# A change to a kernel

A Trainium2 kernel in raw Bass. Each change is traced through the code before it is run; then its result is given, and at the end why.

## The inputs

From the reference program:

~~~python
kernel_name = 'mk_flamingo_gated_d2_seqx_r2_9564f7'
~~~

The reference program's inputs, by name, type and shape:

~~~text
x: float32 [2, 1024, 512]
ctx_512: float32 [2, 2048, 256]
g_xattn: float32 [2]
g_ffn: float32 [2]
L0_xattn_Wk: float32 [512, 512]
L0_xattn_bk: float32 [512]
L0_xattn_Wq: float32 [512, 512]
L0_xattn_bq: float32 [512]
L0_xattn_Wv: float32 [512, 512]
L0_xattn_bv: float32 [512]
L0_xattn_Wck: float32 [256, 512]
L0_xattn_bck: float32 [512]
L0_xattn_Wcq: float32 [512, 512]
L0_xattn_bcq: float32 [512]
L0_xattn_Wcv: float32 [256, 512]
L0_xattn_bcv: float32 [512]
L0_xattn_Wp: float32 [512, 512]
L0_xattn_bp: float32 [512]
L0_ffn_Ws: float32 [512, 8]
L0_ffn_bs: float32 [8]
L0_ffn_W1: float32 [8, 512, 2048]
L0_ffn_b1: float32 [8, 2048]
L0_ffn_W2: float32 [8, 2048, 512]
L0_ffn_b2: float32 [8, 512]
L1_xattn_Wq: float32 [512, 512]
L1_xattn_bq: float32 [512]
L1_xattn_Wk: float32 [256, 512]
L1_xattn_bk: float32 [512]
L1_xattn_Wv: float32 [256, 512]
L1_xattn_bv: float32 [512]
L1_xattn_Wo: float32 [512, 512]
L1_xattn_bo: float32 [512]
L1_ffn_Wr: float32 [512, 8]
L1_ffn_W1: float32 [8, 512, 2048]
L1_ffn_b1: float32 [8, 2048]
L1_ffn_W2: float32 [8, 2048, 512]
L1_ffn_b2: float32 [8, 512]
~~~

## The kernel

This version passes the check below. Parts that the changes do not touch are left out, as marked.

~~~python
from contextlib import ExitStack
import concourse.bass as bass
import numpy as np
from concourse import mybir
F32 = mybir.dt.float32
F32R = mybir.dt.float32r
BF16 = mybir.dt.bfloat16
FP16 = mybir.dt.float16
I32 = mybir.dt.int32
ALU = mybir.AluOpType
ACT = mybir.ActivationFunctionType
AX = mybir.AxisListType
P = 128
B, T, D = 2, 1024, 512
TC, CC = 2048, 256
HEADS, HD = 16, 32
GH = P // HD
NG = HEADS // GH
UNITS = B * NG
BLK = 512
N = B * T
NTILE = N // P
E, F = 8, 2048
FT = F // P
# ... lines 25 to 27 left out
DMA = 16
class Phase:
    def __init__(self, nc, name):
        self.nc, self.name, self.stack, self.sems = nc, name, ExitStack(), []
# ... lines 32 to 34 left out
    def __exit__(self, *what):
        if self.sems and what[0] is None and self.name != "keep":
            numbers = sorted(s.num for s in self.sems)
            runs = [n for n in numbers if n - 1 not in numbers]
            for first, after in zip(runs, runs[1:] + [numbers[-1] + 1]):
                self.nc.all_engine_barrier(
                    sems_to_clear=range(first, max(n for n in numbers if n < after) + 1))
        return self.stack.__exit__(*what)
    def sb(self, name, shape, dtype=F32):
        return self.stack.enter_context(self.nc.sbuf_tensor(f"{self.name}_{name}", shape, dtype))
    def ps(self, name, shape=(P, BLK), dtype=F32):
        return self.stack.enter_context(self.nc.psum_tensor(f"{self.name}_{name}", list(shape), dtype))
# ... lines 47 to 59 stand in the diff
        sloti = ph.sb("sloti", [P, BLK], I32)
        filled, made, loaded, done, ends = (ph.sem(x) for x in ("filled", "made", "loaded", "done", "ends"))
        with nc.Block() as block:
            @block.sync
# ... lines 64 to 69 stand in the diff
                pool.memset(c["onesf"][:, :], 1.0).then_inc(filled, 1)
                pool.memset(c["eps"][:, :], EPS)
                pool.iota(sloti[:, :], pattern=[[1, BLK]], base=0, channel_multiplier=0).then_inc(filled, 1)
                pool.wait_ge(filled, 3)
                pool.affine_select(out=c["ident"][:, :], in_=zero[:, :], compare_op=ALU.not_equal, fill=1.0,
                                   base=0, pattern=[[-1, P]], channel_multiplier=1)
# ... lines 76 to 82 left out
            def _(dve):
                dve.wait_ge(made, 1)
                dve.tensor_copy(c["identr"][:, :], c["ident"][:, :])
                dve.tensor_copy(c["maskq"][:, :], tri[:, 0, :])
                dve.tensor_copy(c["maskk"][:, :], tri[:, 1, :])
                dve.tensor_copy(c["lowerb"][:, :], tri[:, 2, :])
                dve.tensor_copy(c["onesb"][:, :], c["onesf"][:, :])
                dve.tensor_copy(c["slot"][:, :], sloti[:, :]).then_inc(done, 1)
                dve.wait_ge(done, 1)
            @block.scalar
            def _(act):
# ... lines 94 to 317 stand in the diff
BUFS, TOPS, ROWS_DEEP = 2, 4, 10
class Unit:
    def __init__(self, keys, causal, q_src, k_src, v_src, y_dst, row):
        self.keys, self.causal, self.row = keys, causal, row
        self.q_src, self.k_src, self.v_src, self.y_dst = q_src, k_src, v_src, y_dst
class Job:
    def __init__(self, unit, u, qb, first):
        self.unit, self.u, self.qb, self.first = unit, u, qb, first
# ... lines 326 to 331 left out
        self.last = first + self.steps - 1
        self.groups = []
        tails = []
        for t in range(QB // P):
            n = (qb * (QB // P) + t + 1) * P if unit.causal else unit.keys
            self.parts = -(-n // BLK)
            for part in range(self.parts):
                cols = min(BLK, n - part * BLK)
# ... lines 340 to 345 left out
        whole = [kb for kb, n0, masked in self.blocks if not masked]
# ... lines 347 to 353 left out
class Plan:
    def __init__(self, units):
        self.units, self.jobs, n = units, [], 0
# ... lines 357 to 367 left out
        self.turn_at = {m: [] for m in range(-1, n)}
# ... lines 369 to 415 left out
    def place(self, k, m):
# ... lines 417 to 420 left out
        turn = -1 if m < 0 else m + 2
        if self.jobs[j].u >= BUFS:
            turn = max(turn, self.last_of[self.jobs[j].u - BUFS] + 2)
# ... lines 424 to 435 left out
def attention(nc, name, c, units):
    plan = Plan(units)
    jobs, N_STEPS, N_JOBS = plan.jobs, plan.steps, len(plan.jobs)
    KEYS = max(u.keys for u in units)
    RING, SC, DEEP = 3, 3, 5
    ROWS = GH * QB // P
    with Phase(nc, name) as ph:
        KS = [ph.sb(f"keys{b}", [P, GH, KEYS], F32R) for b in range(BUFS)]
        QS = [ph.sb(f"queries{b}", [P, GH, T], F32R) for b in range(BUFS)]
        VS = [ph.sb(f"values{b}", [P, KEYS // P, P]) for b in range(BUFS)]
        KN = [ph.sb(f"keysn{b}", [P, KEYS], F32R) for b in range(BUFS)]
        QN = [ph.sb(f"queriesn{b}", [P, T], F32R) for b in range(BUFS)]
# ... lines 448 to 459 left out
        LEADS = len(plan.groups_at[-1])
# ... lines 461 to 533 left out
                def normalize(j):
                    d = j % DEEP
                    pool.wait_ge(inverted[d], PIECES * (j // DEEP + 1))
                    if j >= DEEP:
                        pool.wait_ge(y_out[d], DMA * (j // DEEP))
                    pool.tensor_tensor(y[d][:, :], both[d][:, 0, :], inv[d][:, :], ALU.mult).then_inc(normed, 1)
# ... lines 540 to 759 left out
    C, TB, J, SLOTS = D // P, BLK // P, T // BLK, 4
# ... lines 761 to 769 left out
        br = ph.sb("br", [P, E])
# ... lines 771 to 775 left out
        xn = [ph.sb(f"xn{s}", [P, D]) for s in range(SLOTS)]
        xT = [ph.sb(f"xT{s}", [P, C, P]) for s in range(2)]
        stats = [ph.sb(f"stats{s}", [P, 6]) for s in range(2)]
        mv = [ph.sb(f"mv{s}", [P, 2]) for s in range(SLOTS)]
        std = [ph.sb(f"std{s}", [P, 1]) for s in range(2)]
        rstd = [ph.sb(f"rstd{s}", [P, 1]) for s in range(2)]
        bank = [ph.ps(f"bank{n}") for n in range(4)]
        turn = [ph.ps(f"turn{n}", (P, C, P)) for n in range(2)]
# ... lines 784 to 897 left out
                def begin(t):
                    dve.wait_ge(product, t + 1)
                    if t == 0:
                        dve.wait_ge(bo_in, DMA)
                    if t >= 2:
                        dve.wait_ge(summed, t - 1)
                    dve.tensor_tensor(tmp[t % 2][:, :], bank[t % 4][:, :], bo[:, :], ALU.add).then_inc(bank_read, 1)
# ... lines 905 to 921 left out
                def normalize(t):
                    dve.wait_ge(rstd_ready, t + 1)
                    if t >= SLOTS:
                        dve.wait_ge(xn_stored[t % SLOTS], DMA * (t // SLOTS))
                        dve.wait_ge(turned, t - SLOTS + 1)
                    dve.tensor_scalar(xn[t % SLOTS][:, :], xnew[t % SLOTS][:, :], mv[t % SLOTS][:, 0:1],
                                      rstd[t % 2][:, :], ALU.subtract, ALU.mult).then_inc(xn_ready, 1)
# ... lines 929 to 953 left out
    def __init__(self, ph):
        self.raw, self.high, self.low = (ph.sb(n, [P, self.SLOTS, self.PART * BLK], t)
                                         for n, t in (("raw", F32), ("high", F32R), ("low", F32R)))
        self.raw_in = [ph.sem(f"raw_in{n}") for n in range(self.SLOTS)]
        self.high_made, self.low_made = ph.sem("high_made"), ph.sem("low_made")
# ... lines 959 to 965 left out
        prob, pos, part, less = (ph.sb(x, [P, NTILE, E]) for x in ("prob", "pos", "part", "less"))
# ... lines 967 to 991 left out
            ph.sem(x) for x in ("chain", "counted", "summed", "expd", "hot_ready", "hot_act", "hot_used", "numbered",
                                "digits_set", "max_off", "placed", "recs_set", "gap_set"))
# ... lines 994 to 999 left out
            def _(pool):
                pool.iota(digit[:, :, :], pattern=[[1, WAYS - 1], [0, E]], base=1, channel_multiplier=0).then_inc(numbered, 1)
                pool.wait_ge(numbered, 1)
                for n in range(ROUNDS):
                    pool.tensor_scalar(digits[:, n, :, :], digit[:, :, :], float(WAYS ** (ROUNDS - 1 - n)), None, ALU.mult
                                       ).then_inc(digits_set, 1)
                pool.iota(tok[:, 0, :], pattern=[[0, NTILE]], base=0, channel_multiplier=1)
                pool.iota(tok[:, 1, :], pattern=[[1, NTILE]], base=0, channel_multiplier=0).then_inc(numbered, 1)
            @block.sync
            def _(sp):
                for m in range(ring.SLOTS):
                    sp.dma_start(ring.raw[:, m, :].rearrange("p (t n) -> p t n", n=BLK),
                                 w1[0:1, :, m * BLK:(m + 1) * BLK].rearrange("e (t p) n -> p (e t) n", p=P)
                                 ).then_inc(ring.raw_in[m], DMA)
# ... lines 1014 to 1128 left out
                        dve.tensor_tensor(hot[:, e, 0:n, :], c["slot"][:, 0:P].unsqueeze(1).to_broadcast([P, n, P]),
                                          place[:, 0:n, e].unsqueeze(2).to_broadcast([P, n, P]), ALU.is_equal
                                          ).then_inc(hot_ready, 1)
# ... lines 1132 to 1138 left out
def experts(nc, name, c, xn, acc, index, weight, k, w1, b1, w2, b2, gelu, ring):
    ST, C = k // P, D // P
    UP = 2 if ST > 2 else 4
# ... lines 1142 to 1144 left out
    RING, GF = ring.SLOTS, 2 * BLK // k
    AHEAD = RING - 1
    TURNS = {HALF + 1: range(0, C // 2), HALF + 2: range(C // 2, C)}
    with Phase(nc, name) as ph:
        raw, wH, wL = ring.raw, ring.high, ring.low
# ... lines 1150 to 1155 left out
        xH = ph.sb("xH", [P, C, k], F32R)
        xL = ph.sb("xL", [P, C, k], F32R)
# ... lines 1158 to 1165 left out
        turn = [ph.ps(f"turn{n}") for n in range(2)]
# ... lines 1167 to 1171 left out
        raw_in, high_made, low_made = ring.raw_in, ring.high_made, ring.low_made
        gathered, scattered = (c["keep"].sem(f"{name}_{x}") for x in ("gathered", "scattered"))
# ... lines 1174 to 1181 left out
        with nc.Block() as block:
# ... lines 1183 to 1195 left out
                def body(e, last):
                    for m in range(RING, CHUNKS):
                        load(e, m)
                        if m == HALF + 1:
                            sp.wait_ge(down_read, e * ST + ST)
                            sp.dma_start(b2b[:, :], b2[bass.ds(e, 1), :].rearrange("e n -> (e n)")
                                         .partition_broadcast(P)).then_inc(b2_in, DMA)
                    if not last:
                        for m in range(RING):
                            load(e + 1, m)
# ... lines 1206 to 1231 left out
            def _(pe):
                def turn_tokens(e, chs=range(C)):
                    pe.wait_ge(gathered, e * (ST * DMA) + ST * DMA)
                    for ch in chs:
                        pe.wait_ge(xT_ready, e * C + (ch + 1))
                        for st in range(ST):
                            mm = pe.transpose(turn[ch % 2][:, st * P:(st + 1) * P], xg[:, st, ch * P:(ch + 1) * P],
                                              c["ident"][:, :])
                        mm.then_inc(turned, 1)
                def body(e, last):
                    pe.wait_ge(xT_ready, e * C + (C + 2))
                    for m in range(CHUNKS):
# ... lines 1244 to 1261 left out
                        for st in range(ST):
                            if m == HALF:
                                pe.wait_ge(down_read, e * ST + (st + 1))
                            for f in range(PART):
                                ft = (m - HALF) * PART + f
                                cols = slice(f * BLK, (f + 1) * BLK)
                                for n, (h, w) in enumerate(((hH, high), (hH, low), (hL, high))):
                                    mm = pe.matmul(down[st][:, :], h[:, ft, st * P:(st + 1) * P], w[:, cols],
# ... lines 1270 to 1280 left out
            def _(act):
# ... lines 1282 to 1284 left out
                def split_high(e, m):
                    act.wait_ge(raw_in[m % RING], e * (CHUNKS // RING * DMA) + (m // RING + 1) * DMA)
# ... lines 1287 to 1292 left out
                    act.activation(wH[:, m % RING, :], raw[:, m % RING, :], ACT.Copy).then_inc(high_made, 1)
                def turned_high(e, chs=range(C), first=False):
                    for ch in chs:
                        act.wait_ge(turned, e * C + (ch + 1))
                        if ch == 0 and not first:
                            act.wait_ge(raised, e * FT)
                        act.activation(xH[:, ch, :], turn[ch % 2][:, 0:k], ACT.Copy).then_inc(x_high, 1)
                def body(e, last):
                    for m in range(CHUNKS):
                        if m in TURNS and not last:
                            turned_high(e + 1, TURNS[m])
                        split = ahead(e, m, last)
                        if split[0] is not None:
                            split_high(*split)
                        for ft in range(m * PART, (m + 1) * PART) if m < HALF else ():
                            act.wait_ge(raised, e * FT + (ft + 1))
                            act.wait_ge(h_ready, e * FT + (ft + 1))
                            for out in (hf[:, ft % GF, :], hH[:, ft, :]):
                                op = act.activation(out, up[ft % UP][:, 0:k], gelu,
                                                    bias=b1T[:, bass.ds(e * FT + ft, 1)])
# ... lines 1313 to 1317 left out
            def _(dve):
                dve.sem_inc(xT_ready, 2)
                dve.sem_inc(down_read, ST)
                dve.sem_inc(low_made, RING)
                dve.sem_inc(h_ready, GF)
# ... lines 1323 to 1327 left out
                def split_low(e, m):
                    dve.wait_ge(high_made, e * CHUNKS + (m + 1))
                    dve.tensor_tensor(wL[:, m % RING, :], raw[:, m % RING, :], wH[:, m % RING, :].bitcast(F32),
                                      ALU.subtract).then_inc(low_made, 1)
                def turned_low(e, chs=range(C)):
                    for ch in chs:
                        dve.wait_ge(x_high, e * C + (ch + 1))
                        dve.tensor_tensor(xL[:, ch, :], turn[ch % 2][:, 0:k], xH[:, ch, :].bitcast(F32),
                                          ALU.subtract).then_inc(xT_ready, 1)
                def body(e, last):
                    for m in range(CHUNKS):
                        if m in TURNS and not last:
                            turned_low(e + 1, TURNS[m])
                        split = ahead(e, m, last)
# ... lines 1342 to 1349 left out
                        for ft in range(m * PART, (m + 1) * PART) if m < HALF else ():
                            dve.wait_ge(gelued, e * FT + (ft + 1 + UP))
                            dve.tensor_tensor(hL[:, ft, :], hf[:, ft % GF, :], hH[:, ft, :].bitcast(F32),
                                              ALU.subtract).then_inc(h_ready, 1)
# ... lines 1354 to 1357 left out
                    for st in range(ST):
                        dve.wait_ge(summed, e * ST + (st + 2))
                        dve.tensor_tensor(tmp[:, st % 2, :], down[st][:, :], b2b[:, :], ALU.add
                                          ).then_inc(down_read, 1)
                        dve.wait_ge(down_read, e * ST + (st + 1 + ST))
# ... lines 1363 to 1371 left out
def program(nc, x, ctx_512, g_xattn, g_ffn, L0_xattn_Wk, L0_xattn_bk, L0_xattn_Wq, L0_xattn_bq, L0_xattn_Wv,
# ... lines 1373 to 1377 left out
    ctx = ctx_512.rearrange("b t d -> (b t) d")
    out = out.rearrange("b t d -> (b t) d")
    def scratch(name, *shape):
        return nc.dram_tensor(name, shape, F32).ap()
    queries, keys, cross_queries = (scratch(f"l0_{n}", UNITS, P, 2, T) for n in ("queries", "keys", "cross_queries"))
    values = scratch("l0_values", UNITS, T, P)
    cross_keys, l1_keys = (scratch(f"{n}_cross_keys", UNITS, P, 2, TC) for n in ("l0", "l1"))
    cross_values, l1_values = (scratch(f"{n}_cross_values", UNITS, TC, P) for n in ("l0", "l1"))
    l1_queries = scratch("l1_queries", UNITS, P, 2, T)
    y_self, y_cross, y1 = (scratch(n, UNITS, P, T) for n in ("l0_y_self", "l0_y_cross", "l1_y"))
# ... lines 1388 to 1403 stand in the diff
                                Unit(TC, False, cross_queries, cross_keys, cross_values, y_cross, u))])
        out_stage(nc, "out0", c, (y_self, y_cross), L0_xattn_Wp, L0_xattn_bp, c["tanhg"][:, 0:1], x, x1, xn1,
                  L0_ffn_Ws, L0_ffn_bs, logits)
        with Phase(nc, "ring0") as ph:
            ring = WeightRing(ph)
# ... lines 1409 to 1415 stand in the diff
        with Phase(nc, "ring1") as ph:
            ring = WeightRing(ph)
            route(nc, "route1", c, logits, k1, c["tanhg"][:, 3:4], index[1], weight[1], ring, L1_ffn_W1)
            experts(nc, "ffn1", c, xn3, out, index[1], weight[1], k1, L1_ffn_W1, L1_ffn_b1, L1_ffn_W2,
                    L1_ffn_b2, ACT.Gelu, ring)
INPUTS = ['x', 'ctx_512', 'g_xattn', 'g_ffn', 'L0_xattn_Wk', 'L0_xattn_bk', 'L0_xattn_Wq', 'L0_xattn_bq',
          'L0_xattn_Wv', 'L0_xattn_bv', 'L0_xattn_Wck', 'L0_xattn_bck', 'L0_xattn_Wcq', 'L0_xattn_bcq',
          'L0_xattn_Wcv', 'L0_xattn_bcv', 'L0_xattn_Wp', 'L0_xattn_bp', 'L0_ffn_Ws', 'L0_ffn_bs', 'L0_ffn_W1',
          'L0_ffn_b1', 'L0_ffn_W2', 'L0_ffn_b2', 'L1_xattn_Wq', 'L1_xattn_bq', 'L1_xattn_Wk', 'L1_xattn_bk',
          'L1_xattn_Wv', 'L1_xattn_bv', 'L1_xattn_Wo', 'L1_xattn_bo', 'L1_ffn_Wr', 'L1_ffn_W1', 'L1_ffn_b1',
          'L1_ffn_W2', 'L1_ffn_b2']
def kernel(**inputs):
# ... lines 1428 to 1433 left out
    for name in INPUTS:
        a = _np.ascontiguousarray(inputs[name])
        arrays[f"in_{name}_dram"] = a
        args.append(nc.dram_tensor(f"in_{name}_dram", a.shape, _mybir.dt.from_np(a.dtype),
                                   kind="ExternalInput").ap())
    args.append(nc.dram_tensor("out_0_dram", (B, T, D), _mybir.dt.float32, kind="ExternalOutput").ap())
# ... lines 1440 to 1442 left out
~~~

## The check

Each version is built for the chip and then run in the instruction-level simulator with its race detector on. The run must end, and the outputs must be finite and agree with the reference within bounds. A version can fail by a data race, a semaphore race, a deadlock, NaN or inf, wrong values, a read of memory that it has not written, or a refusal by the build. The simulator fills memory that was never written with NaN and refuses most reads of bytes that still belong to an earlier tile.

## Change 1, to the kernel above

~~~diff
--- before.py
+++ after.py
@@ -47,13 +47,15 @@
     def sem(self, name):
         self.sems.append(self.stack.enter_context(self.nc.semaphore(f"{self.name}_{name}")))
         return self.sems[-1]
-def constants(nc, keep, g_xattn, g_ffn):
+def constants(keep):
     c = {"keep": keep}
     for name, shape, dtype in (("ident", [P, P], F32), ("identr", [P, P], F32R), ("onesf", [P, P], F32),
                                ("onesb", [P, P], BF16), ("lowerb", [P, P], BF16), ("maskq", [P, P], F32R),
                                ("maskk", [P, P], F32R), ("gates", [P, 4], F32), ("tanhg", [P, 4], F32),
                                ("slot", [P, BLK], FP16), ("eps", [P, 1], F32)):
         c[name] = keep.sb(name, shape, dtype)
+    return c
+def set_constants(nc, c, g_xattn, g_ffn, st, early):
     with Phase(nc, "const") as ph:
         zero = ph.sb("zero", [P, P])
         tri = ph.sb("tri", [P, 3, P])
@@ -64,6 +66,7 @@
             def _(sp):
                 sp.dma_start(c["gates"][:, 0:2], g_xattn.partition_broadcast(P)).then_inc(loaded, DMA)
                 sp.dma_start(c["gates"][:, 2:4], g_ffn.partition_broadcast(P)).then_inc(loaded, DMA)
+                st.begin(sp, early)
             @block.gpsimd
             def _(pool):
                 pool.memset(zero[:, :], 0.0).then_inc(filled, 1)
@@ -94,224 +97,297 @@
                 act.wait_ge(loaded, 2 * DMA)
                 act.activation(c["tanhg"][:, :], c["gates"][:, :], ACT.Tanh).then_inc(ends, 1)
                 act.wait_ge(ends, 1)
-    return c
-def project(nc, name, c, src, tokens, width, norm, rows_out, cols_out):
-    C, NT, J = width // P, BLK // P, tokens // BLK
-    units = 4 * (len(rows_out) + len(cols_out))
-    n_rows = 4 * len(rows_out)
+class Source:
+    def __init__(self, src, tokens, width, norm, rows_out, cols_out, mixed):
+        self.src, self.tokens, self.width, self.norm = src, tokens, width, norm
+        self.outs = [(w, bias, dst, True) for w, bias, dst in rows_out] + [(w, bias, dst, False) for w, bias, dst in cols_out]
+        self.C = width // P
+        if mixed:
+            half = len(self.outs) // 2
+            self.units = [(n, t) for r in range(half) for t in range(4) for n in (r, half + r)]
+        else:
+            self.units = [(n, t) for n in range(len(self.outs)) for t in range(4)]
+        self.blocks = [(b, j) for b in range(B) for j in range(tokens // BLK)]
+class Blocks:
+    def __init__(self, sources, order):
+        nexts = [0] * len(sources)
+        self.at = []
+        for s in order:
+            self.at.append((s,) + sources[s].blocks[nexts[s]])
+            nexts[s] += 1
+        self.units, self.chunks, self.norms = [0], [0], [0]
+        for s, _, _ in self.at:
+            self.units.append(self.units[-1] + len(sources[s].units))
+            self.chunks.append(self.chunks[-1] + sources[s].C)
+            self.norms.append(self.norms[-1] + sources[s].norm)
+        self.rows, self.cols, rows, cols = {}, {}, 0, 0
+        for g, (s, _, _) in enumerate(self.at):
+            for k, (n, _) in enumerate(sources[s].units):
+                if sources[s].outs[n][3]:
+                    self.rows[g, k], rows = rows, rows + 1
+                else:
+                    self.cols[g, k], cols = cols, cols + 1
+        self.n_rows, self.n_cols = rows, cols
+class Projections:
     RING = 4
-    PAIRS = B * J // 2
-    NORM_AT = 2 if units > 4 else 0
-    TURN_AT = max(units // 2, 3)
-    with Phase(nc, name) as ph:
-        raw = ph.sb("raw", [P, 2, C, D])
-        wH, wL = ([ph.sb(f"w{part}{n}", [P, C, D], F32R) for n in range(units // 4)] for part in "HL")
-        br = ph.sb("br", [P, max(1, len(rows_out)), 4])
-        bc = ph.sb("bc", [P, max(1, len(cols_out)), D])
-        xin = ph.sb("xin", [P, NT, width])
-        xn = ph.sb("xn", [P, NT, width]) if norm else xin
-        xH, xL = ([ph.sb(f"x{part}{n}", [P, C, BLK], F32R) for n in range(2)] for part in "HL")
-        stats = ph.sb("stats", [P, NT, 6])
-        mv = ph.sb("mv", [P, NT, 2])
-        std = ph.sb("std", [P, NT])
-        rstd = ph.sb("rstd", [P, NT])
-        high = ph.sb("high", [P, RING, BLK], F32R)
-        lowp = ph.sb("lowp", [P, RING, BLK], F32R)
-        vout = ph.sb("vout", [P, RING, BLK])
-        bank = [ph.ps(f"bank{n}") for n in range(RING)]
-        turn = [ph.ps(f"turn{n}") for n in range(2)]
-        (biases, w_high, w_low, x_used, normed, var_ready, std_ready, turned, x_high, xT_ready, product,
-         split_high, evacuated, chain, stats_ready, x_asked) = (
-            ph.sem(x) for x in ("biases", "w_high", "w_low", "x_used", "normed", "var_ready",
-                                "std_ready", "turned", "x_high", "xT_ready", "product", "split_high",
-                                "evacuated", "chain", "stats_ready", "x_asked"))
-        raw_in = [ph.sem(f"raw_in{n}") for n in range(2)]
-        x_in = c["keep"].sem(f"{name}_x_in")
-        stored = [ph.sem(f"stored{n}") for n in range(RING)]
-        stores = [2 if k < n_rows else 1 for k in range(units)]
-        before = [sum(stores[q] for q in range(k % RING, k, RING)) for k in range(units)]
-        whole = [sum(stores[q] for q in range(s, units, RING)) for s in range(RING)]
-        def loop(eng, body):
-            with eng.Fori(0, PAIRS - 1) as i:
-                for par in range(2):
-                    body(i * 2 + par, par, False)
-            for par in range(2):
-                body(2 * PAIRS - 2 + par, par, par == 1)
-        with nc.Block() as block:
-            @block.sync
-            def _(sp):
-                for s in range(RING):
-                    sp.sem_inc(stored[s], 1)
-                for n, (w, bias, _) in enumerate(rows_out + cols_out):
+    def __init__(self, nc, ph, c, name, sources, order, slots):
+        self.nc, self.name, self.sources, self.slots = nc, name, sources, slots
+        self.plan = Blocks(sources, order)
+        width = max(s.width for s in sources)
+        self.C = width // P
+        self.NT = BLK // P
+        self.weights = [(s, n) for s, source in enumerate(sources) for n in range(len(source.outs))]
+        self.raw = ph.sb("raw", [P, 2 * self.C, D])
+        self.wH, self.wL = ({(s, n): ph.sb(f"w{part}{s}{n}", [P, sources[s].C, D], F32R) for s, n in self.weights}
+                            for part in "HL")
+        self.bias = {(s, n): ph.sb(f"bias{s}{n}", [P, 4 if sources[s].outs[n][3] else D]) for s, n in self.weights}
+        self.xin = [ph.sb(f"xin{n}", [P, self.NT, width]) for n in range(slots)]
+        self.raw_in = {w: c["keep"].sem(f"{name}_raw_in{w[0]}{w[1]}") for w in self.weights}
+        self.bias_in = [ph.sem(f"bias_in{s}") for s in range(len(sources))]
+        self.first_in = ph.sem("first_in")
+        self.x_in = c["keep"].sem(f"{name}_x_in")
+    def raw_of(self, w):
+        s, n = w
+        C = self.sources[s].C
+        at = n % (2 * self.C // C) * C
+        return self.raw[:, at:at + C, :]
+    def begin(self, sp, early):
+        self.load_x(sp, 0, self.first_in)
+        for w in early:
+            self.load_weight(sp, w)
+        for w in self.weights:
+            self.load_bias(sp, w)
+    def load_x(self, eng, g, signal):
+        s, b, j = self.plan.at[g]
+        source = self.sources[s]
+        row = b * source.tokens + j * BLK
+        eng.dma_start(self.xin[g % self.slots][:, :, 0:source.width],
+                      source.src[row:row + BLK, :].rearrange("(t p) d -> p t d", p=P)).then_inc(signal, DMA)
+    def load_weight(self, eng, w):
+        eng.dma_start(self.raw_of(w), self.sources[w[0]].outs[w[1]][0].rearrange("(c p) n -> p c n", p=P)
+                      ).then_inc(self.raw_in[w], DMA)
+    def load_bias(self, eng, w):
+        _, bias, _, rows = self.sources[w[0]].outs[w[1]]
+        if rows:
+            with self.nc.allow_non_contiguous_dma(reason="512 biases, once"):
+                eng.dma_start(self.bias[w][:, :], bias.rearrange("(m p) -> p m", p=P)).then_inc(self.bias_in[w[0]], DMA)
+        else:
+            eng.dma_start(self.bias[w][:, :], bias.partition_broadcast(P)).then_inc(self.bias_in[w[0]], DMA)
+def project(nc, ph, c, st, splits, early, begun):
+    plan, sources, weights, RING, NT = st.plan, st.sources, st.weights, st.RING, st.NT
+    G = len(plan.at)
+    xH, xL = ([ph.sb(f"x{part}{n}", [P, st.C, BLK], F32R) for n in range(2)] for part in "HL")
+    stats = ph.sb("stats", [P, NT, 6])
+    mv = ph.sb("mv", [P, NT, 2])
+    std = ph.sb("std", [P, NT])
+    rstd = ph.sb("rstd", [P, NT])
+    high = ph.sb("high", [P, RING, BLK], F32R)
+    lowp = ph.sb("lowp", [P, RING, BLK], F32R)
+    vout = ph.sb("vout", [P, RING, BLK]) if plan.n_cols else None
+    bank = [ph.ps(f"bank{n}") for n in range(RING)]
+    turn = [ph.ps(f"turn{n}") for n in range(2)]
+    (w_high, w_low, normed, var_ready, std_ready, turned, x_high, xT_ready, product, split_high, evacuated, chain) = (
+        ph.sem(x) for x in ("w_high", "w_low", "normed", "var_ready", "std_ready", "turned", "x_high", "xT_ready",
+                            "product", "split_high", "evacuated", "chain"))
+    row_out = [ph.sem(f"row_out{n}") for n in range(RING)]
+    col_out = [ph.sem(f"col_out{n}") for n in range(RING)]
+    rank = {w: i for i, w in enumerate(sorted(weights, key=lambda w: splits[w]))}
+    def split_at(g, k):
+        return [w for w in sorted(weights, key=rank.get) if splits[w] == (g, k)]
+    def norm_at(g):
+        return (3, 5) if len(sources[plan.at[g][0]].units) > 4 else (0, 0)
+    def turn_at(g):
+        return max(len(sources[plan.at[g][0]].units) // 2, 3)
+    with nc.Block() as block:
+        @block.sync
+        def _(sp):
+            if not begun:
+                st.begin(sp, early)
+            for g, (s, b, j) in enumerate(plan.at):
+                for k, (n, t) in enumerate(sources[s].units):
+                    dst = sources[s].outs[n][2]
+                    sp.wait_ge(evacuated, plan.units[g] + k + 1)
+                    if (g, k) in plan.rows:
+                        r = plan.rows[g, k] % RING
+                        for half, part in ((0, high), (1, lowp)):
+                            sp.dma_start(dst[b * NG + t, :, half, j * BLK:(j + 1) * BLK], part[:, r, :].bitcast(F32)
+                                         ).then_inc(row_out[r], DMA)
+                    else:
+                        v = plan.cols[g, k] % RING
+                        sp.dma_start(dst[b * NG:(b + 1) * NG, j * BLK + t * P:j * BLK + (t + 1) * P, :]
+                                     .rearrange("g p f -> p g f"),
+                                     vout[:, v, :].rearrange("p (g f) -> p g f", f=P)).then_inc(col_out[v], DMA)
+            for n in range(RING):
+                sp.wait_ge(row_out[n], 2 * DMA * len(range(n, plan.n_rows, RING)))
+                if plan.n_cols:
+                    sp.wait_ge(col_out[n], DMA * len(range(n, plan.n_cols, RING)))
+        @block.gpsimd
+        def _(pool):
+            held = {}
+            for w in weights:
+                room = (w[1] % (2 * st.C // sources[w[0]].C)) * sources[w[0]].C // st.C
+                held[w] = [x for x in weights if rank[x] < rank[w] and
+                           (x[1] % (2 * st.C // sources[x[0]].C)) * sources[x[0]].C // st.C == room]
+            waiting = [w for w in sorted(weights, key=rank.get) if w not in early]
+            def load_weights(g):
+                while waiting and splits[waiting[0]][0] <= g:
+                    w = waiting.pop(0)
+                    if held[w]:
+                        pool.wait_ge(w_low, max(rank[x] for x in held[w]) + 1)
+                    st.load_weight(pool, w)
+            for g in range(1, G):
+                if g >= st.slots:
+                    pool.wait_ge(turned, plan.chunks[g - st.slots + 1])
+                st.load_x(pool, g, st.x_in)
+                load_weights(g)
+        @block.tensor
+        def _(pe):
+            def turn_tokens(g):
+                s, slot = plan.at[g][0], g % st.slots
+                if sources[s].norm:
+                    pe.wait_ge(normed, plan.norms[g + 1])
+                elif g:
+                    pe.wait_ge(st.x_in, DMA * g)
+                else:
+                    pe.wait_ge(st.first_in, DMA)
+                for ch in range(sources[s].C):
+                    n = plan.chunks[g] + ch
                     if n >= 2:
-                        sp.wait_ge(w_low, n - 1)
-                    sp.dma_start(raw[:, n % 2, :, :], w.rearrange("(c p) n -> p c n", p=P)).then_inc(raw_in[n % 2], DMA)
-                    if n < len(rows_out):
-                        with nc.allow_non_contiguous_dma(reason="512 biases, once"):
-                            sp.dma_start(br[:, n, :], bias.rearrange("(m p) -> p m", p=P)).then_inc(biases, DMA)
+                        pe.wait_ge(xT_ready, n - 1)
+                    for t in range(NT):
+                        mm = pe.transpose(turn[n % 2][:, t * P:(t + 1) * P], st.xin[slot][:, t, ch * P:(ch + 1) * P],
+                                          c["ident"][:, :])
+                    mm.then_inc(turned, 1)
+            turn_tokens(0)
+            for g, (s, _, _) in enumerate(plan.at):
+                C = sources[s].C
+                pe.wait_ge(xT_ready, plan.chunks[g + 1])
+                for k, (n, t) in enumerate(sources[s].units):
+                    if k == turn_at(g) and g + 1 < G:
+                        turn_tokens(g + 1)
+                    u = plan.units[g] + k
+                    pe.wait_ge(w_low, rank[s, n] + 1)
+                    if u >= RING:
+                        pe.wait_ge(evacuated, u - RING + 1)
+                    part = slice(t * P, (t + 1) * P)
+                    i = 0
+                    for ch in range(C):
+                        for w, x in ((st.wH, xH), (st.wH, xL), (st.wL, xH)):
+                            w, x = w[s, n][:, ch, :], x[g % 2][:, ch, :]
+                            if (g, k) in plan.rows:
+                                mm = pe.matmul(bank[u % RING][:, :], w[:, part], x, start=i == 0, stop=i == 3 * C - 1)
+                            else:
+                                mm = pe.matmul(bank[u % RING][:, :], x[:, part], w, start=i == 0, stop=i == 3 * C - 1)
+                            i += 1
+                    mm.then_inc(product, 1)
+        @block.scalar
+        def _(act):
+            def deviation(g):
+                if sources[plan.at[g][0]].norm:
+                    act.wait_ge(var_ready, plan.norms[g + 1])
+                    act.activation(std[:, :], mv[:, :, 1], ACT.Sqrt, bias=c["eps"][:, :]).then_inc(std_ready, 1)
+            def turned_high(g):
+                for ch in range(sources[plan.at[g][0]].C):
+                    n = plan.chunks[g] + ch
+                    act.wait_ge(turned, n + 1)
+                    if g >= 2 and ch == 0:
+                        act.wait_ge(product, plan.units[g - 1])
+                    act.activation(xH[g % 2][:, ch, :], turn[n % 2][:, :], ACT.Copy).then_inc(x_high, 1)
+            def split(w):
+                act.wait_ge(st.raw_in[w], DMA)
+                act.activation(st.wH[w][:, :, :], st.raw_of(w), ACT.Copy).then_inc(w_high, 1)
+            deviation(0)
+            for w in split_at(-1, 0):
+                split(w)
+            turned_high(0)
+            for s in range(len(sources)):
+                act.wait_ge(st.bias_in[s], DMA * len(sources[s].outs))
+            for g, (s, _, _) in enumerate(plan.at):
+                for k, (n, t) in enumerate(sources[s].units):
+                    if k == norm_at(g)[0] and g + 1 < G:
+                        deviation(g + 1)
+                    if k == turn_at(g) and g + 1 < G:
+                        turned_high(g + 1)
+                    for w in split_at(g, k):
+                        split(w)
+                    if (g, k) not in plan.rows:
+                        continue
+                    u, r = plan.units[g] + k, plan.rows[g, k]
+                    act.wait_ge(product, u + 1)
+                    if r >= RING:
+                        act.wait_ge(row_out[r % RING], 2 * DMA * (r // RING))
+                    act.activation(high[:, r % RING, :], bank[u % RING][:, :], ACT.Identity,
+                                   bias=st.bias[s, n][:, t:t + 1]).then_inc(split_high, 1)
+        @block.vector
+        def _(dve):
+            def measure(g):
+                s, slot = plan.at[g][0], g % st.slots
+                if not sources[s].norm:
+                    return
+                x, i = st.xin[slot], plan.norms[g]
+                if g:
+                    dve.wait_ge(st.x_in, DMA * g)
+                else:
+                    dve.wait_ge(st.first_in, DMA)
+                for t in range(NT):
+                    op = dve.bn_stats(stats[:, t, :], x[:, t, :])
+                op.then_inc(chain, 1)
+                dve.wait_ge(chain, 2 * i + 1)
+                for t in range(NT):
+                    op = dve.bn_aggr(mv[:, t, :], stats[:, t, :])
+                op.then_inc(var_ready, 1)
+            def normalize(g):
+                s, slot = plan.at[g][0], g % st.slots
+                if not sources[s].norm:
+                    return
+                x, i = st.xin[slot], plan.norms[g]
+                dve.wait_ge(std_ready, i + 1)
+                dve.reciprocal(rstd[:, :], std[:, :]).then_inc(chain, 1)
+                dve.wait_ge(chain, 2 * i + 2)
+                for t in range(NT):
+                    op = dve.tensor_scalar(x[:, t, :], x[:, t, :], mv[:, t, 0:1], rstd[:, t:t + 1], ALU.subtract, ALU.mult)
+                op.then_inc(normed, 1)
+            def turned_low(g):
+                for ch in range(sources[plan.at[g][0]].C):
+                    n = plan.chunks[g] + ch
+                    dve.wait_ge(x_high, n + 1)
+                    dve.tensor_tensor(xL[g % 2][:, ch, :], turn[n % 2][:, :], xH[g % 2][:, ch, :].bitcast(F32),
+                                      ALU.subtract).then_inc(xT_ready, 1)
+            def split(w):
+                dve.wait_ge(w_high, rank[w] + 1)
+                dve.tensor_tensor(st.wL[w][:, :, :], st.raw_of(w), st.wH[w][:, :, :].bitcast(F32), ALU.subtract
+                                  ).then_inc(w_low, 1)
+            measure(0)
+            normalize(0)
+            for w in split_at(-1, 0):
+                split(w)
+            turned_low(0)
+            for s in range(len(sources)):
+                dve.wait_ge(st.bias_in[s], DMA * len(sources[s].outs))
+            for g, (s, _, _) in enumerate(plan.at):
+                for k, (n, t) in enumerate(sources[s].units):
+                    if k == norm_at(g)[0] and g + 1 < G:
+                        measure(g + 1)
+                    if k == norm_at(g)[1] and g + 1 < G:
+                        normalize(g + 1)
+                    if k == turn_at(g) and g + 1 < G:
+                        turned_low(g + 1)
+                    for w in split_at(g, k):
+                        split(w)
+                    u = plan.units[g] + k
+                    if (g, k) in plan.rows:
+                        r = plan.rows[g, k]
+                        dve.wait_ge(split_high, r + 1)
+                        dve.scalar_tensor_tensor(out=lowp[:, r % RING, :], in0=bank[u % RING][:, :],
+                                                 scalar=st.bias[s, n][:, t:t + 1], in1=high[:, r % RING, :].bitcast(F32),
+                                                 op0=ALU.add, op1=ALU.subtract).then_inc(evacuated, 1)
                     else:
-                        sp.dma_start(bc[:, n - len(rows_out), :], bias.partition_broadcast(P)).then_inc(biases, DMA)
-                with sp.Fori(0, B) as b:
-                    with sp.Fori(0, J) as j:
-                        i = b * J + j
-                        for k in range(units):
-                            sp.wait_ge(evacuated, i * units + (RING + k + 1))
-                            s = k % RING
-                            if k < n_rows:
-                                dst = rows_out[k // 4][2]
-                                for half, part in ((0, high), (1, lowp)):
-                                    sp.dma_start(dst[bass.ds(b * NG + k % 4, 1), :, half, bass.ds(j * BLK, BLK)]
-                                                 .rearrange("u p n -> (u p) n"),
-                                                 part[:, s, :].bitcast(F32)).then_inc(stored[s], DMA)
-                            else:
-                                n, t = (k - n_rows) // 4, k % 4
-                                dst = cols_out[n][2]
-                                sp.dma_start(dst[bass.ds(b * NG, NG), bass.ds(j * BLK + t * P, P), :]
-                                             .rearrange("g p f -> p g f"),
-                                             vout[:, s, :].rearrange("p (g f) -> p g f", f=P)
-                                             ).then_inc(stored[s], DMA)
-                for s in range(RING):
-                    sp.wait_ge(stored[s], DMA * whole[s] * B * J + 1)
-            @block.gpsimd
-            def _(pool):
-                pool.dma_start(xin[:, :, :], src[0:BLK, :].rearrange("(t p) d -> p t d", p=P)).then_inc(x_in, DMA)
-                with pool.Fori(1, B * J) as i:
-                    pool.wait_ge(x_used, i)
-                    pool.sem_inc(x_asked, 1)
-                    pool.dma_start(xin[:, :, :], src[bass.ds(i * BLK, BLK), :].rearrange("(t p) d -> p t d", p=P)
-                                   ).then_inc(x_in, DMA)
-            @block.tensor
-            def _(pe):
-                def turn_tokens(i):
-                    pe.wait_ge(normed, i + 1)
-                    for ch in range(C):
-                        pe.wait_ge(xT_ready, i * C + (ch + 1))
-                        for t in range(NT):
-                            mm = pe.transpose(turn[ch % 2][:, t * P:(t + 1) * P], xn[:, t, ch * P:(ch + 1) * P],
-                                              c["ident"][:, :])
-                        mm.then_inc(turned, 1)
-                def body(i, par, last):
-                    pe.wait_ge(xT_ready, i * C + (C + 2))
-                    for k in range(units):
-                        if k == TURN_AT and not last:
-                            turn_tokens(i + 1)
-                        if k % 4 == 0:
-                            pe.wait_ge(w_low, k // 4 + 1)
-                        pe.wait_ge(evacuated, i * units + (k + 1))
-                        t = k % 4
-                        part = slice(t * P, (t + 1) * P)
-                        n = 0
-                        for ch in range(C):
-                            for w, x in ((wH, xH), (wH, xL), (wL, xH)):
-                                w, x = w[k // 4][:, ch, :], x[par][:, ch, :]
-                                if k < n_rows:
-                                    w = w[:, part]
-                                    mm = pe.matmul(bank[k % RING][:, :], w, x, start=n == 0, stop=n == 3 * C - 1)
-                                else:
-                                    x = x[:, part]
-                                    mm = pe.matmul(bank[k % RING][:, :], x, w, start=n == 0, stop=n == 3 * C - 1)
-                                n += 1
-                        mm.then_inc(product, 1)
-                pe.sem_inc(product, 1)
-                turn_tokens(0)
-                loop(pe, body)
-            @block.scalar
-            def _(act):
-                def deviation(i):
-                    if norm:
-                        act.wait_ge(var_ready, i + 1)
-                        act.activation(std[:, :], mv[:, :, 1], ACT.Sqrt, bias=c["eps"][:, :]).then_inc(std_ready, 1)
-                def turned_high(i, par, first=False):
-                    for ch in range(C):
-                        act.wait_ge(turned, i * C + (ch + 1))
-                        if not first and ch == 0:
-                            act.wait_ge(product, (i - 1) * units + 1)
-                        act.activation(xH[par][:, ch, :], turn[ch % 2][:, :], ACT.Copy).then_inc(x_high, 1)
-                def body(i, par, last):
-                    for k in range(units):
-                        if k == NORM_AT and not last:
-                            deviation(i + 1)
-                        if k == TURN_AT and not last:
-                            turned_high(i + 1, 1 - par)
-                        if k >= n_rows:
-                            continue
-                        act.wait_ge(product, i * units + (k + 2))
-                        act.wait_ge(stored[k % RING], i * (DMA * whole[k % RING]) + (DMA * before[k] + 1))
-                        act.activation(high[:, k % RING, :], bank[k % RING][:, :], ACT.Identity,
-                                       bias=br[:, k // 4, k % 4:k % 4 + 1]).then_inc(split_high, 1)
-                deviation(0)
-                for n in range(units // 4):
-                    act.wait_ge(raw_in[n % 2], DMA * (n // 2 + 1))
-                    act.activation(wH[n][:, :, :], raw[:, n % 2, :, :], ACT.Copy).then_inc(w_high, 1)
-                    if n == 0:
-                        turned_high(0, 0, True)
-                act.wait_ge(biases, DMA * (units // 4))
-                loop(act, body)
-            @block.vector
-            def _(dve):
-                dve.sem_inc(evacuated, RING)
-                dve.sem_inc(xT_ready, 2)
-                links = 2 if norm else 0
-                def prepare(i, first=False):
-                    dve.wait_ge(x_in, i * DMA + DMA)
-                    if norm:
-                        for t in range(NT):
-                            op = dve.bn_stats(stats[:, t, :], xin[:, t, :])
-                        op.then_inc(chain, 1)
-                        dve.wait_ge(chain, i * links + 1)
-                        dve.sem_inc(stats_ready, 1)
-                        for t in range(NT):
-                            op = dve.bn_aggr(mv[:, t, :], stats[:, t, :])
-                        op.then_inc(var_ready, 1)
-                        dve.wait_ge(std_ready, i + 1)
-                        dve.reciprocal(rstd[:, :], std[:, :]).then_inc(chain, 1)
-                        dve.wait_ge(chain, i * links + 2)
-                        if not first:
-                            dve.wait_ge(turned, i * C)
-                        for t in range(NT):
-                            op = dve.tensor_scalar(xn[:, t, :], xin[:, t, :], mv[:, t, 0:1], rstd[:, t:t + 1],
-                                                   ALU.subtract, ALU.mult)
-                        op.then_inc(normed, 1)
-                        dve.wait_ge(normed, i + 1)
-                        dve.sem_inc(x_used, 1)
-                    else:
-                        dve.sem_inc(normed, 1)
-                def turned_low(i, par):
-                    for ch in range(C):
-                        dve.wait_ge(x_high, i * C + (ch + 1))
-                        dve.tensor_tensor(xL[par][:, ch, :], turn[ch % 2][:, :], xH[par][:, ch, :].bitcast(F32),
-                                          ALU.subtract).then_inc(xT_ready, 1)
-                    if not norm:
-                        dve.sem_inc(x_used, 1)
-                def body(i, par, last):
-                    rows = 0
-                    for k in range(units):
-                        if k == NORM_AT and not last:
-                            prepare(i + 1)
-                        if k == TURN_AT and not last:
-                            turned_low(i + 1, 1 - par)
-                        s = k % RING
-                        if k < n_rows:
-                            rows += 1
-                            dve.wait_ge(split_high, i * n_rows + rows)
-                            dve.scalar_tensor_tensor(out=lowp[:, s, :], in0=bank[s][:, :],
-                                                     scalar=br[:, k // 4, k % 4:k % 4 + 1],
-                                                     in1=high[:, s, :].bitcast(F32), op0=ALU.add,
-                                                     op1=ALU.subtract).then_inc(evacuated, 1)
-                        else:
-                            dve.wait_ge(product, i * units + (k + 2))
-                            dve.wait_ge(stored[s], i * (DMA * whole[s]) + (DMA * before[k] + 1))
-                            dve.tensor_tensor(vout[:, s, :], bank[s][:, :], bc[:, (k - n_rows) // 4, :],
-                                              ALU.add).then_inc(evacuated, 1)
-                prepare(0, True)
-                for n in range(units // 4):
-                    dve.wait_ge(w_high, n + 1)
-                    dve.tensor_tensor(wL[n][:, :, :], raw[:, n % 2, :, :], wH[n][:, :, :].bitcast(F32),
-                                      ALU.subtract).then_inc(w_low, 1)
-                    if n == 0:
-                        turned_low(0, 0)
-                dve.wait_ge(biases, DMA * (units // 4))
-                loop(dve, body)
+                        v = plan.cols[g, k]
+                        dve.wait_ge(product, u + 1)
+                        if v >= RING:
+                            dve.wait_ge(col_out[v % RING], DMA * (v // RING))
+                        dve.tensor_tensor(vout[:, v % RING, :], bank[u % RING][:, :], st.bias[s, n][:, :], ALU.add
+                                          ).then_inc(evacuated, 1)
 QB = 256
 STEP = 2
 LEAD = 4
@@ -1388,16 +1464,22 @@
     x1, xn1, xn3 = scratch("x1", N, D), scratch("xn1", N, D), scratch("xn3", N, D)
     k0, k1 = N // E, 2 * N // E
     with Phase(nc, "keep") as keep:
-        c = constants(nc, keep, g_xattn, g_ffn)
+        c = constants(keep)
         logits = keep.sb("logits", [P, NTILE, E])
         index = [keep.sb(f"index{n}", [P, E, k // P], I32) for n, k in enumerate((k0, k1))]
         weight = [keep.sb(f"weight{n}", [P, E, k // P]) for n, k in enumerate((k0, k1))]
-        project(nc, "proj0", c, x, T, D, True,
-                [(L0_xattn_Wq, L0_xattn_bq, queries), (L0_xattn_Wk, L0_xattn_bk, keys),
-                 (L0_xattn_Wcq, L0_xattn_bcq, cross_queries)], [(L0_xattn_Wv, L0_xattn_bv, values)])
-        project(nc, "projc", c, ctx, TC, CC, False,
-                [(L0_xattn_Wck, L0_xattn_bck, cross_keys), (L1_xattn_Wk, L1_xattn_bk, l1_keys)],
-                [(L0_xattn_Wcv, L0_xattn_bcv, cross_values), (L1_xattn_Wv, L1_xattn_bv, l1_values)])
+        with Phase(nc, "proj") as ph:
+            context = Source(ctx, TC, CC, False,
+                             [(L0_xattn_Wck, L0_xattn_bck, cross_keys), (L1_xattn_Wk, L1_xattn_bk, l1_keys)],
+                             [(L0_xattn_Wcv, L0_xattn_bcv, cross_values), (L1_xattn_Wv, L1_xattn_bv, l1_values)], True)
+            tokens = Source(x, T, D, True,
+                            [(L0_xattn_Wq, L0_xattn_bq, queries), (L0_xattn_Wk, L0_xattn_bk, keys),
+                             (L0_xattn_Wcq, L0_xattn_bcq, cross_queries)], [(L0_xattn_Wv, L0_xattn_bv, values)], False)
+            st = Projections(nc, ph, c, "proj", [context, tokens], [0, 1, 0, 0, 1, 0, 0, 1, 0, 0, 1, 0], 1)
+            early = [(0, 0), (0, 2), (0, 1), (0, 3)]
+            set_constants(nc, c, g_xattn, g_ffn, st, early)
+            project(nc, ph, c, st, {(0, 0): (-1, 0), (0, 2): (-1, 0), (0, 1): (0, 3), (0, 3): (0, 4), (1, 0): (0, 12),
+                                    (1, 1): (1, 1), (1, 2): (1, 4), (1, 3): (1, 8)}, early, True)
         attention(nc, "attn0", c,
                   [unit for u in range(UNITS)
                    for unit in (Unit(T, True, queries, keys, values, y_self, u),
@@ -1409,7 +1491,10 @@
             route(nc, "route0", c, logits, k0, c["tanhg"][:, 2:3], index[0], weight[0], ring, L0_ffn_W1)
             experts(nc, "ffn0", c, xn1, x1, index[0], weight[0], k0, L0_ffn_W1, L0_ffn_b1, L0_ffn_W2,
                     L0_ffn_b2, ACT.Gelu_apprx_tanh, ring)
-        project(nc, "proj1", c, x1, T, D, True, [(L1_xattn_Wq, L1_xattn_bq, l1_queries)], [])
+        with Phase(nc, "proj1") as ph:
+            tokens = Source(x1, T, D, True, [(L1_xattn_Wq, L1_xattn_bq, l1_queries)], [], False)
+            st = Projections(nc, ph, c, "proj1", [tokens], [0, 0, 0, 0], 2)
+            project(nc, ph, c, st, {(0, 0): (-1, 0)}, [(0, 0)], False)
         attention(nc, "attn1", c, [Unit(TC, False, l1_queries, l1_keys, l1_values, y1, u) for u in range(UNITS)])
         out_stage(nc, "out1", c, (y1,), L1_xattn_Wo, L1_xattn_bo, c["tanhg"][:, 1:2], x1, out, xn3,
                   L1_ffn_Wr, None, logits)
~~~

### Trace

1. The diff, hunk by hunk.
   - `constants` only allocates. `set_constants` fills, and its SP block also runs `st.begin`: `xin[0]` on `first_in`, early weights on `raw_in`, biases on `bias_in`.
   - `Source`, `Blocks` and `Projections` are new: block order, cumulative `units`/`chunks`/`norms`, buffers `raw`, `wH`, `wL`, `bias`, `xin[slots]`, and keep semaphores `raw_in` and `x_in`.
   - `project` is rewritten with static loops: `xH`/`xL`, `high`/`lowp`/`vout` rings of 4, four `bank` and two `turn` PSUM tiles, and semaphores `row_out`, `col_out` and others.
   - `program` calls it as `proj` (12 blocks, slots 1) and as `proj1` (4 blocks, slots 2).

2. Is there room in `proj`? Context `wH`/`wL` take 8 × 4 = 32 KiB, token ones 8 × 8 = 64, `raw` 16, column biases 3 × 2 = 6, `xin` 8, `xH`/`xL` 32, and the rings 24. That makes 182 KiB, plus a few KiB of `keep`, against about 208. PSUM uses six banks. It fits.

3. Does the order match the blocks? `[0,1,0,0,1,0,0,1,0,0,1,0]` has eight 0s (2 × 2048/512) and four 1s (2 × 1024/512). `chunks` runs 0,2,6,8,10,14 and so on, `units` 0,16,32. Rows are 8·8 + 4·12 = 112 and columns 8·8 + 4·4 = 80, which the final SP waits use.

4. Can a load overwrite `raw` while it is being split? Ranks are (0,0)=0, (0,2)=1, (0,1)=2, (0,3)=3, then (1,0) to (1,3)=4..7. Context n=0,1 share the first half of `raw` and n=2,3 the second. At g=1 Pool waits `w_low` 3 for (1,0), 4 for (1,1), 5 for (1,2) and 6 for (1,3). `w_low` comes from DVE after `w_high`, so both readers are finished. Closed.

5. Do those Pool waits deadlock? `w_low` 5 comes from the split at (0,12) and 6 from the split at (1,1). Neither needs x block 2, which Pool loads afterwards. Block 2 is first needed at g=1, k=8. The split of (1,3) at (1,8) needs the load released by `w_low` 6. PE uses n=1 of the tokens at k=4, n=2 at 8 and n=3 at 12, while the splits stand at k=1, 4 and 8. No cycle.

6. Does block 1 get normalized in time? At g=0, k=3 DVE runs `measure(1)` after `x_in` ≥ 16. Pool issues that load after `turned` ≥ chunks[1]=2. ACT at k=3 waits `var_ready` 1, and DVE at k=5 waits `std_ready` 1. `chain` values are 1 and 2. PE at k=8 waits `normed` 1. In-place normalization follows `bn_stats` behind DVE's own wait on `chain`, and PE reads only after `normed`. Closed.

7. Are `turn`, `xH` and banks safe? PE before chunk n waits `xT_ready` ≥ n-1, meaning chunk n-2 has been read by ACT and then DVE. ACT for g≥2 waits `product` ≥ `units[g-1]`, so block g-2's matmuls are done. Unit u waits `evacuated` ≥ u-3, and for a row `evacuated` follows `split_high`, so ACT and DVE do not share a bank in time. All reads of PSUM are by ACT or DVE and writes to it by PE. Closed.

8. Are output slots safe? For row r=4 ACT waits `row_out[0]` ≥ 32, both stores of row 0. Row 4's stores on that semaphore are issued only after `evacuated`, hence after the wait. The last row, 111, waits on slot 3 for 32·27. Columns are alike, with 16 per store. No two rows' increments mix here.

9. Does anything break at the `const` phase exit? Only `filled`, `made`, `loaded`, `done` and `ends` are cleared. `first_in`, `bias_in` and `raw_in` live outside it, and their DMAs target tensors allocated outside it. Bias waits use the full total of 4·16 per source. Closed.

10. Can two x loads share `x_in` in `proj`? With slots=1, load g waits `turned` ≥ `chunks[g]`. The transposes of block g-1 ran only after `x_in` ≥ 16·(g-1), directly on PE or through DVE and `normed`. Load g-1 had landed, so one load at most is in flight.

11. The same question in `proj1`, where slots=2 and C=4, with `chunks` 0,4,8,12,16. Pool's code is `if g >= st.slots: pool.wait_ge(turned, plan.chunks[g - st.slots + 1])`. At g=1 there is no wait, and `load_x(pool, 1, st.x_in)` goes out at once. At g=2 the wait is `turned` ≥ chunks[1]=4. Those four come from block 0, which used `first_in` and `normed` 1. Nothing in that chain reads `x_in`, so load 2 can be issued while load 1 is unfinished. Both increment `x_in` by 16.

12. Who waits in that window? DVE's `measure(1)` at g=0, k=0 has `dve.wait_ge(st.x_in, DMA * g)`, that is 16. Does another wait order it before load 2? `measure(1)` comes after `turned_low(0)`, but Pool's release needs only `turned` 4, which PE gives before DVE ends that step. Load 2 does not wait for `measure(1)`. The value 16 can therefore be met by increments of load 2 mixed with those of load 1. The Trainium skill's DMA page warns of exactly this: two DMAs in flight on one semaphore can fill the count before the earlier one has landed, and one queue does not order completions.

13. The middle trip: at g=3 Pool waits `turned` ≥ 8, block 1, which needs `x_in` ≥ 16 only. Load 2 may still be in flight, and `measure(2)` waits for 32. The fault recurs. If load 1 were behind, `bn_stats` would read unfinished bytes of `xin[1]`. The slots themselves are distinct, so the first thing wrong is the ambiguous wait.

14. Other operands of `proj1`: `vout` is None with no columns and no line touches it; `(g, k) in plan.rows` always holds. `split_at(-1, 0)` gives the single weight, loaded early on SP. Nothing further.

15. Weighing: the `proj` call closes on every count traced. In `proj1` the shared `x_in` with two loads in flight leaves the wait of 16 open to different increments. Under usual timing the values would come out right, since load 1 starts much earlier, so wrong numbers are unlikely. A race detector that follows semaphore increments should object to `x_in`. The forecast is a semaphore race, with the doubt resting on how strictly increments of one Pool queue are judged.

Verdict before the run: it fails with a semaphore race (chance of passing: 33 in 100).

### Result

The version failed with a semaphore race.

~~~text
SemaphoreRace: DVE (I-25344) waits for semaphore $249 keep_proj1_x_in >= 16, which can be met by Pool (I-24909) (incremented it to 16) and also by Pool (I-24911) (incremented it to 32): on hardware the wait may pass after either.
~~~

## Trying a fix

Steps 11 to 13 found it: `keep_proj1_x_in` is `st.x_in`, Pool's I-24909 and I-24911 are loads 1 and 2, and DVE's I-25344 is the wait in `measure(1)`. Pool must see load g-1 land before issuing load g; that needs no extra semaphore.

~~~diff
--- before.py
+++ after.py
@@ -239,4 +239,6 @@
                 if g >= st.slots:
                     pool.wait_ge(turned, plan.chunks[g - st.slots + 1])
+                if g > 1:
+                    pool.wait_ge(st.x_in, DMA * (g - 1))
                 st.load_x(pool, g, st.x_in)
                 load_weights(g)
~~~

Every increment of load g now follows all increments up to 16·(g-1), so a wait for that count cannot be met by load g, whether or not the waiter has run. Both slots of `proj1` stay. Pool waits only on a load it has already issued, so no cycle appears; in `proj` the wait is implied by `turned`. No count or space changes. The remaining risk is a fault hidden behind the first one. Chance of passing: 86 in 100.

The patched version passed the check.

The run confirms that the new `pool.wait_ge` cures the race, and the check found no second fault behind it; the patched version was not run on a chip. Both `xin` slots remain, and a load can still run beside work on the previous block. Given up is the overlap of two x loads: in `proj1`, loads 1 and 2, or 2 and 3, can no longer be in flight together. In `proj` they never were. The "must" above is too strong: with one semaphore for each slot, loads 1 and 2 could still be in flight together without this race.

## Why change 1 failed

The Trainium skill's DMA page gives the rule: up to sixteen engines finish independently, so while two loads are in flight on one semaphore, a wait for the first one's count can pass before that load has landed. An increment that a wait does not count is safe if it is ordered after that wait or after the increments that it counts; the new wait supplies the second order. Before the change, one `xin` and `pool.wait_ge(x_used, i)` gave that order. On a chip `bn_stats` could have read unfinished bytes of `xin[1]`.

The trace in hindsight. The forecast of a semaphore race was right. Steps 11 and 12 decided it, and step 13 correctly extends it to loads 2 and 3, though its g=3 is Pool's last trip, not a middle one. The doubt in step 15, how strictly increments of one Pool queue are judged, is settled: issue from the same queue does not order the completions. Step 10's argument for one slot holds, and the patched version gives `proj1` the same property for the loads on `x_in` by a direct wait, since `turned` supplies it only where `slots` is 1.

To carry over. When a change deepens a DMA input buffer from one slot to several, check whether each load's release still depends on the previous load having landed. If it does not, a running count on one shared semaphore can be met by the wrong load.
